# A change to a kernel

A Trainium2 kernel in raw Bass. Each change is traced through the code before it is run; then its result is given, and at the end why.

## The inputs

The reference program's inputs, by name, type and shape:

~~~text
x: float32 [16, 64, 512]
ctx_4096: float32 [16, 64, 512]
mask_BxSxS2_ff0: float32 [16, 64, 64]
g_xattn: float32 [2]
g_ffn: float32 [2]
L0_xattn_Wq: float32 [64, 64]
L0_xattn_bq: float32 [64]
L0_xattn_Wk: float32 [64, 64]
L0_xattn_bk: float32 [64]
L0_xattn_Wv: float32 [64, 64]
L0_xattn_bv: float32 [64]
L0_xattn_Wo: float32 [64, 64]
L0_xattn_bo: float32 [64]
L0_ffn_W_base: float32 [512, 512]
L0_ffn_b_base: float32 [512]
L0_ffn_W_router: float32 [8, 512]
L0_ffn_lora_A: float32 [8, 16, 512]
L0_ffn_lora_B: float32 [8, 512, 16]
L1_xattn_wq: float32 [512, 4096]
L1_xattn_wk: float32 [512, 1024]
L1_xattn_wv: float32 [512, 1024]
L1_xattn_wo: float32 [4096, 512]
L1_ffn_gate_qweight: int32 [64, 1376]
L1_ffn_gate_scales: float32 [4, 1376]
L1_ffn_gate_qzeros: int32 [4, 172]
L1_ffn_gate_g_idx: int32 [512]
L1_ffn_up_qweight: int32 [64, 1376]
L1_ffn_up_scales: float32 [4, 1376]
L1_ffn_up_qzeros: int32 [4, 172]
L1_ffn_up_g_idx: int32 [512]
L1_ffn_down_qweight: int32 [172, 512]
L1_ffn_down_scales: float32 [10, 512]
L1_ffn_down_qzeros: int32 [10, 64]
L1_ffn_down_g_idx: int32 [1376]
~~~

## The kernel

This version passes the check below. Parts that the changes do not touch are left out, as marked.

~~~python
from contextlib import ExitStack
import numpy as np
import concourse.bass as bass
from concourse import mybir
F32 = mybir.dt.float32
F32R = mybir.dt.float32r
I32 = mybir.dt.int32
U32 = mybir.dt.uint32
ALU = mybir.AluOpType
ACT = mybir.ActivationFunctionType
AX = mybir.AxisListType
P = 128
B, C, D = 16, 64, 512
TOK = B * C
NT = TOK // P
BT = P // C
DC = D // P
HALF = 512
NHALF = TOK // HALF
TPH = HALF // P
EPS = 1e-5
# ... lines 22 to 27 left out
NE, RANK = 8, 16
LORA_SCALE = 32.0 / 16.0
NQ, NKV, DK = 32, 8, 128
GRP = NQ // NKV
PIECES = 6
INTER, PACK, BITS = 1376, 8, 4
NTI = -(-INTER // P)
GK, GD = D // 128, INTER // 128
MATS = (("gate", D, INTER, GK), ("up", D, INTER, GK), ("down", INTER, D, GD))
QCOLS = 344
QPIECES = INTER // QCOLS
WIDE_UNITS = 2 * DC * QPIECES
Q_UNITS = WIDE_UNITS + NTI
# ... lines 41 to 46 stand in the diff
def carve(buf, *parts):
    views, at = {}, 0
    for name, length in parts:
        views[name] = buf[:, at:at + length]
# ... lines 51 to 53 left out
def build_program(nc, a, out):
    with ExitStack() as top:
        def sbuf(ctx, name, shape, dt=F32):
            return ctx.enter_context(nc.sbuf_tensor(name, shape, dt))
        ps = top.enter_context(nc.psum_tensor("ps", [P, 8, 512], F32))
        x = sbuf(top, "x", [P, NT, D])
        ident = sbuf(top, "ident", [P, P])
        gate = sbuf(top, "gate", [P, 4])
        stats = sbuf(top, "stats", [P, NT, 6])
        mv = sbuf(top, "mv", [P, NT, 2])
        veps = sbuf(top, "veps", [P, NT])
# ... lines 65 to 67 left out
        g["piece_landed"] = [top.enter_context(nc.semaphore(f"piece_landed{i}")) for i in range(2)]
        g["nib"] = sbuf(top, "nib", [P, 1], I32)
        for name in ("wdh_ready", "wdl_ready", "hh_ready", "hl_ready"):
            g[name] = top.enter_context(nc.semaphore(name))
        g["iota"] = sbuf(top, "iota", [P, NE])
        for name in ("high_ready", "low_ready", "lora_landed", "tables_stored"):
            g[name] = top.enter_context(nc.semaphore(name))
        g["table_landed"] = top.enter_context(nc.semaphore("table_landed"))
        g["table_wide"] = nc.dram_tensor("table_wide", (2 * GK * QPIECES, 2 * QCOLS), F32).ap()
        g["table_down"] = nc.dram_tensor("table_down", (GD, 2 * D), F32).ap()
        g["w_wide"] = nc.dram_tensor("w_wide", (2 * DC * P, INTER), F32).ap()
        g["w_down"] = nc.dram_tensor("w_down", (INTER, D), F32).ap()
        g["w_stored"] = [top.enter_context(nc.semaphore(f"w_stored{i}")) for i in range(2)]
# ... lines 81 to 89 left out
        for name in ("n1", "n2", "n3"):
            g[name] = norm_sems(lambda sem_name: top.enter_context(nc.semaphore(sem_name)), name)
        g["wf_landed"] = [top.enter_context(nc.semaphore(f"wf_landed{i}")) for i in range(4)]
        for name in ("wide_high", "wide_low"):
            g[name] = top.enter_context(nc.semaphore(name))
        with ExitStack() as first:
# ... lines 96 to 102 left out
            views = carve(shared, ("wb_raw", DC * D), ("la_raw", DC * (NE * RANK + NE)), ("lb", D), ("bb", D),
                          ("table", 2 * INTER), ("zu", INTER), ("zq", INTER // PACK), ("group", 3 * Q_CHUNKS))
            g["wb_raw"] = views["wb_raw"].rearrange("p (c n) -> p c n", c=DC)
            g["la_raw"] = views["la_raw"].rearrange("p (c n) -> p c n", c=DC)
            for name in ("lb", "bb", "table"):
                g[name] = views[name]
            for name in ("zu", "zq"):
                g[name] = views[name].bitcast(I32)
            g["group"] = views["group"].rearrange("p (k n) -> p k n", k=3)
# ... lines 112 to 117 stand in the diff
            rotary_attention(nc, a, g)
        with ExitStack() as last:
            g["h"] = sbuf(last, "h", [P, NTI, TOK])
            g["wd"] = sbuf(last, "wd", [P, NTI, D])
            for name, cols in (("hh", TOK), ("hl", TOK), ("wdh", D), ("wdl", D)):
                g[name] = sbuf(last, name, [P, 2, cols], F32R)
            gate_up(nc, a, g)
            down(nc, a, g, out)
WK, Q01, Q23, WV, O01, O23 = range(PIECES)
# ... lines 127 to 130 left out
    if piece in (WK, WV):
        return buf[:, 0:DC * DK].rearrange("p (c n) -> p c n", c=DC)
    if piece in (Q01, Q23):
# ... lines 134 to 136 left out
    if piece in (WK, WV):
        return g["wkv" + part][:, 0 if piece == WK else 1, :, :]
    if piece in (Q01, Q23):
# ... lines 140 to 143 left out
def load_piece(sp, a, g, pair, odd, piece, first=False):
    if not first:
        sp.wait_ge(g["low_ready"], piece_number(pair, odd, piece) - 1)
    dst = stage_view(g, piece)
    landed = g["piece_landed"][piece % 2]
    kv, w = 2 * pair + odd, 2 * DK
    if piece in (WK, WV):
        src = a["wk" if piece == WK else "wv"].rearrange("(c p) n -> p c n", p=P)[:, :, bass.ds(kv * DK, DK)]
    elif piece in (Q01, Q23):
# ... lines 153 to 155 left out
    sp.dma_start(dst, src).then_inc(landed, 16)
def landed_count(pair, odd, piece):
    return 16 * (PIECES // 2 * (2 * pair + odd) + piece // 2 + 1)
def high_piece(act, g, pair, odd, piece):
    act.wait_ge(g["piece_landed"][piece % 2], landed_count(pair, odd, piece))
    act.activation(piece_view(g, odd, piece, "h"), stage_view(g, piece), ACT.Copy).then_inc(g["high_ready"], 1)
def low_piece(pool, g, pair, odd, piece):
    pool.wait_ge(g["high_ready"], piece_number(pair, odd, piece) + 1)
    pool.tensor_tensor(piece_view(g, odd, piece, "l"), stage_view(g, piece),
                       piece_view(g, odd, piece, "h").bitcast(F32), ALU.subtract).then_inc(g["low_ready"], 1)
def windowed_attention(nc, a, g):
    ps, x, ident, gate = g["ps"], g["x"], g["ident"], g["gate"]
    stats, mv, veps, rstd, mhalf = g["stats"], g["mv"], g["veps"], g["rstd"], g["mhalf"]
    with ExitStack() as ctx:
        def sb(name, shape, dt=F32):
            return ctx.enter_context(nc.sbuf_tensor(name, shape, dt))
        def sem(name):
            return ctx.enter_context(nc.semaphore(name))
# ... lines 174 to 182 left out
        xn = sb("xn", [P, 2, D])
# ... lines 184 to 206 left out
        var_ready = sem("var_ready")
        rstd_ready = sem("rstd_ready")
# ... lines 209 to 228 left out
        out_done = sem("out_done")
        x_ready = sem("x_ready")
        st = stat_sems(sem)
        n1 = g["n1"]
        aggr_done = sem("next_rows_aggr")
# ... lines 234 to 269 left out
        def _(pool):
# ... lines 271 to 274 left out
            def scale_of_rows(i):
                pool.wait_ge(var_ready, i + 1)
                pool.tensor_tensor(rstd[:, i:i + 1], veps[:, i:i + 1], mhalf[:, i:i + 1], ALU.pow).then_inc(rstd_ready, 1)
            def next_scales(first, last, groups):
                pool.wait_ge(next_var, groups)
                pool.tensor_tensor(rstd[:, first:last], veps[:, first:last], mhalf[:, first:last], ALU.pow).then_inc(next_rstd, 1)
# ... lines 281 to 613 left out
    return {n: sem(f"next_{n}") for n in ("sums_done",)}
def row_sums(dve, g, st, i):
    dve.bn_stats(g["stats"][:, i, :], g["x"][:, i, :]).then_inc(st["sums_done"], 1)
def norm_rows(dve, g, n, xn, i):
    if i >= 2:
        dve.wait_ge(n["xt_done"], i - 1)
    dve.tensor_scalar(xn[:, i % 2, :], g["x"][:, i, :], g["mv"][:, i, 0:1], g["rstd"][:, i:i + 1],
                      ALU.subtract, ALU.mult).then_inc(n["xn_ready"], 1)
def norm_turn(pe, g, n, xn, banks, i):
    pe.wait_ge(n["xn_ready"], i + 1)
    if i >= len(banks):
        pe.wait_ge(n["xl_ready"], i - len(banks) + 1)
    for c in range(DC):
        last = pe.transpose(g["ps"][:, banks[i % len(banks)], c * P:(c + 1) * P], xn[:, i % 2, c * P:(c + 1) * P], g["ident"][:, :])
    last.then_inc(n["xt_done"], 1)
# ... lines 629 to 632 left out
def norm_low(dve, g, n, banks, i):
    dve.wait_ge(n["xh_ready"], i + 1)
    t = slice(i * P, (i + 1) * P)
    dve.tensor_tensor(g["xl"][:, :, t], g["ps"][:, banks[i % len(banks)], :].rearrange("p (c t) -> p c t", c=DC),
                      g["xh"][:, :, t].bitcast(F32), ALU.subtract).then_inc(n["xl_ready"], 1)
def three_passes(pe, dst, lhs, rhs, chunks, first=True, final=True):
    for c in range(chunks):
        (lh, ll), (rh, rl) = lhs(c), rhs(c)
        pe.matmul(dst, lh, rh, start=(first and c == 0), stop=False)
        pe.matmul(dst, lh, rl, start=False, stop=False)
        last = pe.matmul(dst, ll, rh, start=False, stop=(final and c == chunks - 1))
    return last
def lora_loads(sp, a, g):
# ... lines 646 to 650 left out
    sp.dma_start(g["lb"], a["lora_B"]).then_inc(landed, 16)
# ... lines 652 to 654 left out
LORA_LOADS = 7
# ... lines 656 to 670 left out
def unpack_zeros(dve, g, link):
# ... lines 672 to 681 left out
    dve.tensor_scalar(table[down, D:2 * D], zu[down, 0:D], 1.0, None, ALU.add).then_inc(g["tables_stored"], 1)
# ... lines 683 to 688 left out
        last = dve.scalar_tensor_tensor(f[:, part], t[:, part], float(groups), s4[:, part], ALU.mult, ALU.add)
    link(last)
    for part, groups in ((slice(0, 2 * DC), GK), (slice(2 * DC, Q_CHUNKS), GD)):
        last = dve.tensor_scalar(t[:, part], f[:, part], float(groups - 1), 0.0, ALU.min, ALU.max)
# ... lines 693 to 739 left out
def multiply_scales(pool, g, u):
# ... lines 741 to 743 left out
    pool.tensor_tensor(w, w, g["sz"][0:rows, u % 2, 0:cols], ALU.mult).then_inc(g["w_ready"], 1)
def store_weights(sp, g, u):
    rows, cols = unit_shape(u)
    if u < WIDE_UNITS:
        chunk, q = u // QPIECES, u % QPIECES
        dst = g["w_wide"][chunk * P:chunk * P + rows, q * QCOLS:(q + 1) * QCOLS]
    else:
        r0 = (u - WIDE_UNITS) * P
        dst = g["w_down"][r0:r0 + rows, :]
    sp.wait_ge(g["w_ready"], u + 1)
    sp.dma_start(dst, g["dq"][0:rows, u % 2, 0:cols]).then_inc(g["w_stored"][u % 2], 16)
def routed_lora(nc, a, g):
    ps, x, ident, gate = g["ps"], g["x"], g["ident"], g["gate"]
    ER = NE * RANK
    with ExitStack() as ctx:
        def sb(name, shape, dt=F32):
            return ctx.enter_context(nc.sbuf_tensor(name, shape, dt))
        def sem(name):
            return ctx.enter_context(nc.semaphore("b_" + name))
        xn = sb("b_xn", [P, 2, D])
# ... lines 764 to 769 left out
        hT = sb("hT", [P, TOK])
        lg = sb("lg", [P, NT, NE])
# ... lines 772 to 774 left out
        dl = sb("dl", [P, NT])
        e2 = sb("e2", [P, NT])
        den = sb("den", [P, NT])
        w1 = sb("w1", [P, NT])
# ... lines 779 to 786 stand in the diff
        wh_ready = sem("wh_ready")
        wl_ready = sem("wl_ready")
        gb_ready = sem("gb_ready")
        xb_ready = sem("xb_ready")
        step = sem("step")
        n = g["n1"]
        n2 = g["n2"]
        sums_done = sem("sums_done")
        aggr_done = sem("aggr_done")
        var_ready = sem("var_ready")
        rstd_ready = sem("rstd_ready")
        c_landed = [sem(f"c_landed{i}") for i in range(C_RING)]
        ch_ready = sem("ch_ready")
        cl_ready = sem("cl_ready")
        small_done = sem("small_done")
        small_ready = sem("small_ready")
# ... lines 803 to 806 left out
        wx_ready = sem("wx_ready")
        wxT_done = sem("wxT_done")
        hw_ready = sem("hw_ready")
        out_done = sem("out_done")
# ... lines 811 to 822 stand in the diff
                  .then_inc(g["tables_stored"], 16)
                sp.dma_start(g["table_down"], g["table"][DOWN_ROW:DOWN_ROW + GD, 0:2 * D]).then_inc(g["tables_stored"], 16)
            for u in range(DC * NHALF):
                c, h = u % DC, u // DC
                if u >= C_RING:
                    sp.wait_ge(cl_ready, u - C_RING + 1)
                sp.dma_start(c_raw[:, u % C_RING, :], cT[:, c, h * HALF:(h + 1) * HALF]).then_inc(c_landed[u % C_RING], 16)
# ... lines 830 to 835 left out
        def _(pool):
            pool.wait_ge(g["lora_landed"], 16 * LORA_LOADS)
# ... lines 838 to 843 left out
            def bias_added(i):
                pool.wait_ge(n["xn_ready"], i + 1)
                pool.tensor_tensor(x[:, i, :], x[:, i, :], gb[:, :], ALU.add).then_inc(xb_ready, 1)
            def low_context(u):
                c, h = u % DC, u // DC
                t = slice(h * HALF, (h + 1) * HALF)
                pool.wait_ge(ch_ready, u + 1)
                pool.tensor_tensor(cl[:, c, t], c_raw[:, u % C_RING, :], ch[:, c, t].bitcast(F32), ALU.subtract)\
                    .then_inc(cl_ready, 1)
            def scale_of_rows(i):
                pool.wait_ge(var_ready, i + 1)
                pool.tensor_tensor(g["rstd"][:, i:i + 1], g["veps"][:, i:i + 1], g["mhalf"][:, i:i + 1], ALU.pow)\
                    .then_inc(rstd_ready, 1)
# ... lines 857 to 875 stand in the diff
            act.activation(lah[:, :, :], la_raw[:, :, :], ACT.Copy).then_inc(wh_ready, 1)
            norm_high(act, g, n, XT, NT - 1)
            act.activation(wbh[:, :, :], wb_raw[:, :, :], ACT.Copy).then_inc(wh_ready, 1)
            high_piece(act, g, 0, 0, WK)
            high_piece(act, g, 0, 0, Q01)
            def high_context(u):
                c, h = u % DC, u // DC
                act.wait_ge(c_landed[u % C_RING], 16 * (u // C_RING + 1))
                act.activation(ch[:, c, h * HALF:(h + 1) * HALF], c_raw[:, u % C_RING, :], ACT.Copy).then_inc(ch_ready, 1)
            for h in range(NHALF):
                act.wait_ge(small_done, h + 1)
                act.activation(lgT[:, h * HALF:(h + 1) * HALF], ps[0:NE, SMALL[h], :], ACT.Copy).then_inc(small_ready, 1)
                high_context(h)
            for h in range(NHALF):
                act.wait_ge(small_done, NHALF + h + 1)
                act.activation(hT[:, h * HALF:(h + 1) * HALF], ps[:, SMALL[h], :], ACT.Copy).then_inc(small_ready, 1)
# ... lines 892 to 902 stand in the diff
        def _(dve):
            norm_rows(dve, g, n, xn, NT - 1)
            norm_low(dve, g, n, XT, NT - 1)
            chain = [0]
            def link(ins):
                chain[0] += 1
                ins.then_inc(step, 1)
                dve.wait_ge(step, chain[0])
# ... lines 911 to 923 left out
            link(dve.tensor_scalar(den[:, :], e2[:, :], 1.0, None, ALU.add))
            link(dve.reciprocal(w1[:, :], den[:, :]))
            link(dve.tensor_tensor(w2[:, :], w1[:, :], e2[:, :], ALU.mult))
            for i in range(NT):
                dve.tensor_scalar(wa[:, i, :], iota[:, :], idxf[:, i, 0:1], w1[:, i:i + 1], ALU.is_equal, ALU.mult)
# ... lines 929 to 968 stand in the diff
            pe.wait_ge(wl_ready, 1)
            def small(part, h):
                cols = slice(ER, ER + NE) if part == 0 else slice(0, ER)
                t = slice(h * HALF, (h + 1) * HALF)
                if part == 0:
                    pe.wait_ge(n["xl_ready"], TPH * (h + 1))
                else:
                    pe.wait_ge(small_ready, h + 1)
                three_passes(pe, ps[0:cols.stop - cols.start, SMALL[h], :], lambda c: (lah[:, c, cols], lal[:, c, cols]),
                             lambda c: (g["xh"][:, c, t], g["xl"][:, c, t]), DC).then_inc(small_done, 1)
# ... lines 979 to 981 left out
            pe.wait_ge(small_ready, NHALF)
            for i in range(NT):
                last = pe.transpose(ps[:, LG, NE * i:NE * i + NE], lgT[:, i * P:(i + 1) * P], ident[0:NE, 0:NE])
            last.then_inc(lg_done, 1)
            small(1, 1)
            def base(i):
                t = slice(i * P, (i + 1) * P)
                if i >= 5:
# ... lines 990 to 1013 stand in the diff
    SCALE = float(np.float32(1.0) / np.sqrt(np.float32(DK)))
    NROT = 1 + GRP
    HP = GRP // 2
    GROUPS = HP * BT
    PACK2 = 2 * C
    KEYS = GROUPS * C
    PAIRS, SLOTS2, STEPS2 = NKV // 2, 2 * NHALF, 2 * NHALF * TPH
    HEAD = 5
    BODY = range(HEAD, HEAD + STEPS2)
    PIECE_AT = {1: WK, 2: Q01, 3: Q23, 4: WV, 5: O01, 6: O23}
    ROTARY_OF = {0: (0, 1), 1: (2, 3), 2: (4,), 3: ()}
    BANK_OF = (0, 1, 0, 1, 0)
# ... lines 1026 to 1031 left out
        piece = PIECE_AT.get(c % NT)
# ... lines 1033 to 1038 left out
        return n - 1 if 1 <= n <= Q_UNITS else None
    with ExitStack() as ctx:
        def sb(name, shape, dt=F32):
            return ctx.enter_context(nc.sbuf_tensor(name, shape, dt))
# ... lines 1043 to 1049 stand in the diff
        n3 = g["n3"]
        rows_aggr = sem("rows_aggr")
        rows_var = sem("rows_var")
        rows_rstd = sem("rows_rstd")
        XT3 = (0, 1)
        v = sb("v", [P, NT, DK])
        mask = sb("mask", [P, NT, BT * C])
        xn = sb("c_xn", [P, 2, D])
        s, pr = (xn[:, j, :].rearrange("p (b k) -> p b k", b=2) for j in range(2))
# ... lines 1059 to 1070 left out
        oh = sb("oh", [P, 2, GRP * P], F32R)
        ol = sb("ol", [P, 2, GRP * P], F32R)
        n = g["n2"]
        st = stat_sems(sem)
# ... lines 1075 to 1084 stand in the diff
        sc_done = sem("sc_done")
        masked = sem("masked")
        min_ready = sem("min_ready")
        exp_ready = sem("exp_ready")
# ... lines 1089 to 1095 left out
        x_ready = sem("x_ready")
        PROJ = (0, 1)
        SC, TR, PV, WO = 2, 3, (4, 5), (6, 7)
        XT = (2, 3, 6, 7)
        weighted_sum = ps[:, PV[0]:PV[1] + 1, 0:KEYS].rearrange("p k (h q) -> p k h q", h=GRP)
        def by_batch(buf, c):
            return buf[:, c % 2, :].rearrange("p (h k q) -> p k h q", h=GRP, k=BT)
        def value_banks(b, sl):
            return (PV[0], PV[1]) if sl == 0 and isinstance(b, int) and b == 0 else (PROJ[1], PROJ[1])
# ... lines 1105 to 1111 stand in the diff
                                 a["mask"].rearrange("(i b) q k -> b q i k", b=BT)[k]).then_inc(loaded, 16)
            load_packed(sp, a, g, 0)
            load_packed(sp, a, g, 1)
            def load_number(k):
                if k < PIECES * NKV:
                    load_piece(sp, a, g, k // (2 * PIECES), k // PIECES % 2, k % PIECES)
            for k in (O23, PIECES + WK, PIECES + Q01):
                load_number(k)
            def step(b, c, last=False):
                n = step_number(b, c)
                due = piece_due(c, last)
                if due:
                    piece, db, odd = due
                    load_number(PIECES * (2 * (b + db) + odd) + piece + 2)
                u = unit_at(n)
                if u is not None:
                    if 2 <= u + 2 < Q_UNITS:
                        load_packed(sp, a, g, u + 2)
                    store_weights(sp, g, u)
                if last and c == NT:
                    sp.wait_ge(g["low_ready"], PIECES * NKV)
                    for i in range(2):
                        sp.wait_ge(g["w_stored"][i], 16 * len(range(i, Q_UNITS, 2)))
                    for k in range(4):
                        load_wide(sp, g, k)
# ... lines 1137 to 1144 left out
        def _(pool):
# ... lines 1146 to 1149 left out
            def rotary_sum(b, sl, p):
                r = NROT * sl + p
                h = sl % NHALF
                pool.wait_ge(rope_a, SLOTS2 * NROT * b + r + 1)
                if sl >= 1:
                    pool.wait_ge(sc_done, STEPS2 * b + max(TPH * (sl - 1), 1))
# ... lines 1156 to 1162 left out
            def step(b, c, last=False):
                sl, j = c // TPH, c % TPH
                if projecting(c, last):
                    for p in ROTARY_OF[j]:
                        rotary_sum(b, sl + 1, p)
                due = piece_due(c, last)
                if due:
                    piece, db, odd = due
                    low_piece(pool, g, b + db, odd, piece)
                u = unit_at(step_number(b, c))
                if u is not None:
                    subtract_zeros(pool, g, u)
                    multiply_scales(pool, g, u)
                    if u + 2 < Q_UNITS:
                        gather_scales(pool, g, u + 2)
                if last and 0 <= c - NT - 4 < 4:
                    low_wide(pool, g, c - NT - 4)
                if last and 0 <= c - NT - 3 < EARLY:
                    rows_scale(c - NT - 3, c - NT - 2, c - NT - 2)
# ... lines 1182 to 1196 left out
        def _(act):
            def high_part(b, piece, odd):
                before = SLOTS2 * b + NHALF * odd
                if piece == WK:
                    act.wait_ge(proj_done, NROT * (before - 1) + 1)
                elif piece == Q01:
                    act.wait_ge(proj_done, NROT * (before - 1) + 3)
                elif piece == Q23:
                    act.wait_ge(proj_done, NROT * before)
                elif piece == WV:
                    act.wait_ge(vproj_done, before)
# ... lines 1208 to 1210 left out
            def values_out(b, sl):
                act.wait_ge(vproj_done, SLOTS2 * b + sl + 1)
# ... lines 1213 to 1215 left out
            def values(b, sl):
                h = sl % NHALF
                act.wait_ge(vtr_done, SLOTS2 * b + sl + 1)
                if sl >= NHALF:
                    act.wait_ge(pv_done, step_number(b, TPH * (sl - 1)))
                act.activation(v[:, h * TPH:(h + 1) * TPH, :],
                               ps[:, value_banks(b, sl)[1], :].rearrange("p (i d) -> p i d", i=TPH),
                               ACT.Copy).then_inc(v_ready, 1)
# ... lines 1224 to 1248 left out
            def step(b, c, last=False):
# ... lines 1250 to 1267 left out
                if u is not None:
                    weights_to_float(act, g, u)
                if last and 0 <= c - NT - 4 < 4:
                    act.wait_ge(proj_done, NROT * SLOTS2 * PAIRS)
                    high_wide(act, g, c - NT - 4)
                if last and 0 <= c - NT - 5 < EARLY:
# ... lines 1274 to 1282 stand in the diff
                step(0, c)
            for b in range(PAIRS - 1):
                for c in BODY:
                    step(b, c)
            for c in BODY:
                step(PAIRS - 1, c, last=True)
        @block.vector
        def _(dve):
            def rotary(b, sl, p):
                r = NROT * sl + p
                count = NROT * SLOTS2 * b + r
                bank = ps[:, PROJ[BANK_OF[p]], :].rearrange("p (b t) -> p b t", t=C)
                dve.wait_ge(proj_done, count + 1)
                if r >= 2:
                    dve.wait_ge(rope_ready, count - 1)
                A = ra[:, r % 2, :].rearrange("p (b t) -> p b t", t=C)
                R_ = rb[:, r % 2, :].rearrange("p (b t) -> p b t", t=C)
                nb = HALF // C
                hd = DK // 2
                dve.tensor_tensor(A, bank, cs[:, 0, :].unsqueeze(1).broadcast_to([P, nb, C]), ALU.mult)
                dve.tensor_tensor(R_[0:hd], bank[hd:DK], cs[0:hd, 1, :].unsqueeze(1).broadcast_to([hd, nb, C]), ALU.mult)
                dve.tensor_tensor(R_[hd:DK], bank[0:hd], cs[hd:DK, 1, :].unsqueeze(1).broadcast_to([hd, nb, C]), ALU.mult)\
                   .then_inc(rope_a, 1)
# ... lines 1306 to 1326 left out
            def rows_variance(first, last, groups):
                dve.wait_ge(st["sums_done"], last)
# ... lines 1329 to 1332 left out
                dve.tensor_scalar(g["veps"][:, first:last], g["mv"][:, first:last, 1], EPS, None, ALU.add).then_inc(rows_var, 1)
            def add(b, c, last):
                i, m = c % NT, step_number(b, c)
                dve.wait_ge(wo_done, m + 1)
                dve.scalar_tensor_tensor(x[:, i, :], ps[:, WO[c % 2], :], gate[:, 1:2], x[:, i, :], ALU.mult, ALU.add)\
                   .then_inc(x_ready, 1)
                if last and c >= NT:
                    dve.wait_ge(x_ready, m + 1)
                    row_sums(dve, g, st, i)
                    if i < EARLY:
                        rows_variance(i, i + 1, i + 1)
            def step(b, c, last=False):
                sl, j = c // TPH, c % TPH
                if tile_exists(c, last):
                    minimum(b, c)
                u = unit_at(step_number(b, c))
                units = ROTARY_OF[j] if projecting(c, last) else ()
                for p in units[:1]:
                    rotary(b, sl + 1, p)
                if tile_exists(c - 3, last):
                    add(b, c - 3, last)
                if tile_exists(c - 2, last):
                    low_out(b, c - 2)
                if tile_exists(c, last):
                    one_over_sums(b, c)
                for p in units[1:]:
                    rotary(b, sl + 1, p)
                if u is not None and u + 1 < Q_UNITS:
                    unpack_weights(dve, g, u + 1)
                if last and c == NT + 4:
                    dve.wait_ge(g["w_ready"], Q_UNITS)
                if last and 0 <= c - NT - 4 < EARLY:
                    dve.wait_ge(rows_rstd, c - NT - 3)
# ... lines 1366 to 1383 stand in the diff
                for c in BODY:
                    step(b, c)
            for c in BODY:
                step(PAIRS - 1, c, last=True)
            rows_variance(EARLY, NT, EARLY + 1)
        @block.tensor
        def _(pe):
            def project(b, sl, p):
                h = sl % NHALF
                count = NROT * (SLOTS2 * b + sl)
                t = slice(h * HALF, (h + 1) * HALF)
                dst = ps[:, PROJ[BANK_OF[p]], :]
                if p == 0 and sl >= 1:
                    pe.wait_ge(rope_a, count)
                elif p == 1 and sl >= 1:
                    pe.wait_ge(v_ready, SLOTS2 * b + sl)
                elif p >= 2:
                    pe.wait_ge(rope_a, count + p - 1)
                pieces = PIECES * (2 * b + sl // NHALF)
                if p == 0:
                    pe.wait_ge(low_ready, pieces + WK + 1)
                    last = three_passes(pe, dst, lambda k: (wkvh[:, 0, k, :], wkvl[:, 0, k, :]),
                                        lambda k: (ch[:, k, t], cl[:, k, t]), DC)
                else:
                    pe.wait_ge(low_ready, pieces + (Q01 if p <= 2 else Q23) + 1)
                    cols = slice((p - 1) * DK, p * DK)
                    last = three_passes(pe, dst, lambda k: (wqh[:, k, cols], wql[:, k, cols]),
                                        lambda k: (g["xh"][:, k, t], g["xl"][:, k, t]), DC)
                last.then_inc(proj_done, 1)
            def project_v(b, sl):
                h = sl % NHALF
                t = slice(h * HALF, (h + 1) * HALF)
                if sl >= 1:
                    pe.wait_ge(rope_a, NROT * (SLOTS2 * b + sl) + 4)
                pe.wait_ge(low_ready, PIECES * (2 * b + sl // NHALF) + WV + 1)
                three_passes(pe, ps[:, value_banks(b, sl)[0], :], lambda k: (wkvh[:, 1, k, :], wkvl[:, 1, k, :]),
                             lambda k: (ch[:, k, t], cl[:, k, t]), DC).then_inc(vproj_done, 1)
            def turn_v(b, sl):
                pe.wait_ge(vT_ready, SLOTS2 * b + sl + 1)
                for i in range(TPH):
                    last = pe.transpose(ps[:, value_banks(b, sl)[1], i * P:(i + 1) * P], vT[:, i * P:(i + 1) * P], ident[:, :])
                last.then_inc(vtr_done, 1)
            def scores(b, c):
                m, i = step_number(b, c), c % NT
                if c % TPH == 0:
                    pe.wait_ge(rope_ready, NROT * (SLOTS2 * b + c // TPH + 1))
                if c >= 1:
                    pe.wait_ge(masked, m)
                dst = ps[:, SC, 0:KEYS]
# ... lines 1433 to 1439 left out
            def turn(b, c):
# ... lines 1441 to 1444 left out
                dst = ps[:, TR, 0:KEYS]
# ... lines 1446 to 1448 left out
            def weighted(b, c):
# ... lines 1450 to 1453 left out
                if c % TPH == 0:
                    pe.wait_ge(v_ready, SLOTS2 * b + c // TPH + 1)
# ... lines 1456 to 1459 left out
            def project_out(b, c):
                m, head = step_number(b, c), c // NT
                if c % NT == 0:
                    pe.wait_ge(low_ready, PIECES * (2 * b + head) + O23 + 1)
                pe.wait_ge(ol_ready, m + 1)
                if c >= 2:
                    pe.wait_ge(x_ready, m - 1)
# ... lines 1467 to 1476 stand in the diff
                    project(b, sl + 1, p)
                if tile_exists(c - 3, last):
                    project_out(b, c - 3)
                if tile_exists(c - 2, last):
                    weighted(b, c - 2)
                for p in units[1:]:
                    project(b, sl + 1, p)
                if more and j == 2:
                    project_v(b, sl + 1)
                if more and j == 3:
                    turn_v(b, sl + 1)
                if tile_exists(c + 1, last):
                    scores(b, c + 1)
                if last and c == NT + 5:
                    pe.wait_ge(rope_a, NROT * SLOTS2 * PAIRS)
# ... lines 1492 to 1510 stand in the diff
                    step(b, c)
            for c in BODY:
                step(PAIRS - 1, c, last=True)
def wide_view(buf, k):
    return buf[:, k % 4, :].rearrange("p (c n) -> p c n", c=DC)[:, :, 0:inner(k // 2)]
def load_wide(sp, g, k):
    t, m = k // 2, k % 2
    wide = g["w_wide"].rearrange("(m c p) n -> m p c n", m=2, c=DC)
# ... lines 1519 to 1528 left out
def gate_up(nc, a, g):
    ps, x, ident, gate, h, wd = g["ps"], g["x"], g["ident"], g["gate"], g["h"], g["wd"]
    with ExitStack() as ctx:
        def sb(name, shape, dt=F32):
            return ctx.enter_context(nc.sbuf_tensor(name, shape, dt))
        def sem(name):
            return ctx.enter_context(nc.semaphore("d_" + name))
        xn = sb("d_xn", [P, 2, D])
# ... lines 1537 to 1540 left out
        step = sem("step")
# ... lines 1542 to 1545 left out
        XT = (4, 5, 6, 7)
# ... lines 1547 to 1566 left out
        def _(act):
# ... lines 1568 to 1572 left out
            for t in range(NTI):
# ... lines 1574 to 1582 left out
                if t == 2:
                    act.wait_ge(wd_landed, 32)
                    act.wait_ge(h_ready, NHALF)
                    down_high(act, g, 0)
        @block.vector
        def _(dve):
            chain = [0]
            def link(ins):
                chain[0] += 1
                ins.then_inc(step, 1)
                dve.wait_ge(step, chain[0])
# ... lines 1594 to 1599 left out
            for t in range(NTI):
                w = inner(t)
                for hf in range(NHALF):
# ... lines 1603 to 1605 left out
                    dve.scalar_tensor_tensor(h[0:w, t, hf * HALF:(hf + 1) * HALF], sg[0:w, hf, :], 0.5, ps[0:w, gu_bank(t, hf, 1), :],
                                             ALU.mult, ALU.mult).then_inc(h_ready, 1)
# ... lines 1608 to 1610 left out
        def _(pe):
            def products(t, hf, m):
# ... lines 1613 to 1617 left out
                three_passes(pe, ps[0:w, gu_bank(t, hf, m), :], lambda c: (wide_view(wh, k)[:, c, :], wide_view(wl, k)[:, c, :]),
                             lambda c: (g["xh"][:, c, tok], g["xl"][:, c, tok]), DC).then_inc(gu_done, 1)
# ... lines 1620 to 1645 left out
def down(nc, a, g, out):
    ps, x, gate, h, wd = g["ps"], g["x"], g["gate"], g["h"], g["wd"]
    with ExitStack() as ctx:
        def sb(name, shape, dt=F32):
            return ctx.enter_context(nc.sbuf_tensor(name, shape, dt))
        def sem(name):
            return ctx.enter_context(nc.semaphore("e_" + name))
# ... lines 1653 to 1656 left out
        out_done = sem("out_done")
# ... lines 1658 to 1686 left out
        def _(pe):
            for t in range(NTI):
# ... lines 1689 to 1691 left out
                for i in range(NT):
                    tok = slice(i * P, (i + 1) * P)
                    last = three_passes(pe, ps[:, i, :], lambda c: (hh[0:w, t % 2, tok], hl[0:w, t % 2, tok]),
                                        lambda c: (wdh[0:w, t % 2, :], wdl[0:w, t % 2, :]), 1,
                                        first=(t == 0), final=(t == NTI - 1))
# ... lines 1697 to 1701 left out
def constants():
# ... lines 1703 to 1707 left out
    rope = np.concatenate([np.concatenate([cos, cos]), np.concatenate([-sin, sin])], axis=1)
    ch = np.arange(P)
# ... lines 1710 to 1763 left out
~~~

## The check

Each version is built for the chip and then run in the instruction-level simulator with its race detector on. The run must end, and the outputs must be finite and agree with the reference within bounds. A version can fail by a data race, a semaphore race, a deadlock, NaN or inf, wrong values, a read of memory that it has not written, or a refusal by the build. The simulator fills memory that was never written with NaN and refuses most reads of bytes that still belong to an earlier tile.

## Change 1, to the kernel above

~~~diff
--- before.py
+++ after.py
@@ -41,6 +41,7 @@
 Q_CHUNKS = 2 * DC + NTI
 C_RING = 4
 EARLY = 5
+LORA_ROWS = 6
 DOWN_ROW = 32
 def inner(t):
     return min(P, INTER - P * t)
@@ -112,6 +113,9 @@
             windowed_attention(nc, a, g)
             for name in ("ch", "cl"):
                 g[name] = sbuf(first, name, [P, DC, TOK], F32R)
+            g["cs"] = sbuf(first, "cs", [P, 2, C])
+            for name in ("proj_done", "vproj_done"):
+                g[name] = first.enter_context(nc.semaphore(name))
             for part in ("h", "l"):
                 g["wkv" + part] = sbuf(first, "wkv" + part, [P, 2, DC, DK], F32R)
             routed_lora(nc, a, g)
@@ -779,8 +783,8 @@
         w2 = sb("w2", [P, NT])
         wa = sb("wa", [P, NT, NE])
         wc = sb("wc", [P, NT, NE])
-        wx = sb("wx", [P, 2, ER])
-        hwT = sb("hwT", [P, 2, P])
+        wx = sb("wx", [P, NT, ER])
+        hwT = sb("hwT", [P, TOK])
         c_raw = sb("c_raw", [P, C_RING, HALF])
         ch, cl = g["ch"], g["cl"]
         wb_raw, la_raw, lb, bb, iota = (g[name] for name in ("wb_raw", "la_raw", "lb", "bb", "iota"))
@@ -811,12 +815,13 @@
         x_ready = sem("x_ready")
         XT = (0, 1)
         SMALL = (2, 3)
-        LG, WX, OUT = 4, 5, (6, 7, 0, 1, 4)
+        LG, WX, OUT = 4, 5, (0, 1, 6, 7, 4)
         XT2 = SMALL
         block = ctx.enter_context(nc.Block())
         @block.sync
         def _(sp):
             cT = a["ctxT"].rearrange("(c p) t -> p c t", p=P)
+            sp.dma_start(g["cs"][:, :, :], a["rope"].rearrange("p (a t) -> p a t", a=2)).then_inc(g["lora_landed"], 16)
             def store_tables():
                 sp.wait_ge(g["tables_stored"], 1)
                 sp.dma_start(g["table_wide"].rearrange("(r q) n -> r (q n)", q=QPIECES), g["table"][0:2 * GK, :])\
@@ -857,19 +862,27 @@
             low_context(0)
             low_context(1)
             pool.wait_ge(gb_ready, 1)
-            pool.wait_ge(wx_ready, 1)
+            pool.wait_ge(wx_ready, NHALF)
             bias_added(0)
             bias_added(1)
-            for i in range(2, NT):
+            low_context(2)
+            bias_added(2)
+            low_context(3)
+            bias_added(3)
+            scale_of_rows(0)
+            low_piece(pool, g, 0, 0, Q23)
+            scale_of_rows(1)
+            bias_added(4)
+            bias_added(5)
+            low_piece(pool, g, 0, 0, WV)
+            scale_of_rows(2)
+            bias_added(6)
+            scale_of_rows(3)
+            bias_added(7)
+            for i in range(4, NT):
                 low_context(i)
-                bias_added(i)
-                if i - 2 < EARLY:
-                    scale_of_rows(i - 2)
-            low_piece(pool, g, 0, 0, Q23)
-            low_piece(pool, g, 0, 0, WV)
+                scale_of_rows(i)
             pool.wait_ge(g["tables_stored"], 33)
-            for i in range(EARLY, NT):
-                scale_of_rows(i)
         @block.scalar
         def _(act):
             act.wait_ge(g["lora_landed"], 16 * LORA_LOADS)
@@ -892,11 +905,13 @@
             act.wait_ge(diff_ready, 1)
             act.activation(e2[:, :], dl[:, :], ACT.Exp).then_inc(e2_ready, 1)
             act.activation(gb[:, :], bb[:, :], ACT.Copy, scale=gate[:, 2:3]).then_inc(gb_ready, 1)
-            for u in range(NHALF, DC * NHALF):
+            for u in range(NHALF, 6):
                 high_context(u)
-            for i in range(EARLY):
-                if i < 2:
-                    high_piece(act, g, 0, 0, (Q23, WV)[i])
+            high_piece(act, g, 0, 0, Q23)
+            high_piece(act, g, 0, 0, WV)
+            for u in range(6, DC * NHALF):
+                high_context(u)
+            for i in range(LORA_ROWS):
                 act.wait_ge(out_done, i + 1)
                 norm_high(act, g, n2, XT2, i)
         @block.vector
@@ -929,40 +944,38 @@
                 last = dve.tensor_scalar(wc[:, i, :], iota[:, :], idxf[:, i, 1:2], w2[:, i:i + 1], ALU.is_equal, ALU.mult)
             link(last)
             link(dve.tensor_tensor(wa[:, :, :], wa[:, :, :], wc[:, :, :], ALU.add))
-            def widen(i):
-                if i >= 2:
-                    dve.wait_ge(wxT_done, i - 1)
-                dve.tensor_scalar(wx[:, i % 2, :].rearrange("p (e r) -> p e r", e=NE),
-                                  wa[:, i, :].unsqueeze(2).broadcast_to([P, NE, RANK]), LORA_SCALE, None, ALU.mult)\
+            for h in range(NHALF):
+                tiles = slice(h * TPH, (h + 1) * TPH)
+                dve.tensor_scalar(wx[:, tiles, :].rearrange("p i (e r) -> p i e r", e=NE),
+                                  wa[:, tiles, :].unsqueeze(3).broadcast_to([P, TPH, NE, RANK]), LORA_SCALE, None, ALU.mult)\
                    .then_inc(wx_ready, 1)
-            widen(0)
-            dve.wait_ge(small_ready, 2 * NHALF)
-            for i in range(NT + 1):
-                if i + 1 < NT:
-                    widen(i + 1)
-                if i < NT:
-                    dve.wait_ge(wxT_done, i + 1)
-                    if i >= 2:
-                        dve.wait_ge(out_done, i - 1)
-                    dve.tensor_tensor(hwT[:, i % 2, :], ps[:, WX, 0:P], hT[:, i * P:(i + 1) * P], ALU.mult)\
-                       .then_inc(hw_ready, 1)
-                if i >= 1:
-                    j = i - 1
-                    dve.wait_ge(out_done, i)
-                    dve.wait_ge(xb_ready, i)
-                    dve.scalar_tensor_tensor(x[:, j, :], ps[:, OUT[j % 5], :], gate[:, 2:3], x[:, j, :], ALU.mult, ALU.add)\
-                       .then_inc(x_ready, 1)
-                    dve.wait_ge(x_ready, i)
-                    dve.bn_stats(g["stats"][:, j, :], x[:, j, :]).then_inc(sums_done, 1)
-                    dve.wait_ge(sums_done, i)
-                    dve.bn_aggr(g["mv"][:, j, :], g["stats"][:, j, :]).then_inc(aggr_done, 1)
-                    dve.wait_ge(aggr_done, i)
-                    dve.tensor_scalar(g["veps"][:, j:j + 1], g["mv"][:, j, 1:2], EPS, None, ALU.add).then_inc(var_ready, 1)
-                if 0 <= i - 2 < EARLY:
-                    dve.wait_ge(rstd_ready, i - 1)
-                    norm_rows(dve, g, n2, xn, i - 2)
-                if 0 <= i - 4 < EARLY:
-                    norm_low(dve, g, n2, XT2, i - 4)
+            def weighted_hidden(h):
+                dve.wait_ge(wxT_done, h + 1)
+                dve.wait_ge(small_ready, NHALF + h + 1)
+                t = slice(h * HALF, (h + 1) * HALF)
+                dve.tensor_tensor(hwT[:, t], ps[:, WX, :], hT[:, t], ALU.mult).then_inc(hw_ready, 1)
+            def add(j):
+                dve.wait_ge(out_done, j + 1)
+                dve.wait_ge(xb_ready, j + 1)
+                dve.scalar_tensor_tensor(x[:, j, :], ps[:, OUT[j % 5], :], gate[:, 2:3], x[:, j, :], ALU.mult, ALU.add)\
+                   .then_inc(x_ready, 1)
+                dve.wait_ge(x_ready, j + 1)
+                dve.bn_stats(g["stats"][:, j, :], x[:, j, :]).then_inc(sums_done, 1)
+                dve.wait_ge(sums_done, j + 1)
+                dve.bn_aggr(g["mv"][:, j, :], g["stats"][:, j, :]).then_inc(aggr_done, 1)
+                dve.wait_ge(aggr_done, j + 1)
+                dve.tensor_scalar(g["veps"][:, j:j + 1], g["mv"][:, j, 1:2], EPS, None, ALU.add).then_inc(var_ready, 1)
+            weighted_hidden(0)
+            for i in range(NT):
+                add(i)
+                if 0 <= i - 1 < LORA_ROWS:
+                    dve.wait_ge(rstd_ready, i)
+                    norm_rows(dve, g, n2, xn, i - 1)
+                if 0 <= i - 3 < LORA_ROWS:
+                    norm_low(dve, g, n2, XT2, i - 3)
+                if i == 1:
+                    weighted_hidden(1)
+            norm_low(dve, g, n2, XT2, LORA_ROWS - 1)
         @block.tensor
         def _(pe):
             norm_turn(pe, g, n, xn, XT, NT - 1)
@@ -990,24 +1003,52 @@
                     pe.wait_ge(x_ready, i - 4)
                 three_passes(pe, ps[:, OUT[i % 5], :], lambda c: (g["xh"][:, c, t], g["xl"][:, c, t]),
                              lambda c: (wbh[:, c, :], wbl[:, c, :]), DC, final=False)
+            def weights_turned(h):
+                pe.wait_ge(wx_ready, h + 1)
+                if h >= 1:
+                    pe.wait_ge(hw_ready, h)
+                for j in range(TPH):
+                    last = pe.transpose(ps[:, WX, j * P:(j + 1) * P], wx[:, h * TPH + j, :], ident[:, :])
+                last.then_inc(wxT_done, 1)
             def experts(i):
-                pe.wait_ge(wx_ready, i + 1)
-                if i >= 1:
-                    pe.wait_ge(hw_ready, i)
-                pe.transpose(ps[:, WX, 0:P], wx[:, i % 2, :], ident[:, :]).then_inc(wxT_done, 1)
-                if i >= 1 and i + 3 < NT:
-                    base(i + 3)
-                pe.wait_ge(hw_ready, i + 1)
-                pe.matmul(ps[:, OUT[i % 5], :], hwT[:, i % 2, :], lb[:, :], start=False, stop=True).then_inc(out_done, 1)
+                pe.wait_ge(hw_ready, i // TPH + 1)
+                pe.matmul(ps[:, OUT[i % 5], :], hwT[:, i * P:(i + 1) * P], lb[:, :], start=False, stop=True).then_inc(out_done, 1)
+            def rows_turned(i):
+                norm_turn(pe, g, n2, xn, XT2, i)
             pe.wait_ge(wl_ready, 2)
             for i in range(4):
                 base(i)
-            for i in range(NT):
-                experts(i)
-                if i == 3:
-                    pe.wait_ge(small_ready, 2 * NHALF)
-                if 0 <= i - 3 < EARLY:
-                    norm_turn(pe, g, n2, xn, XT2, i - 3)
+            weights_turned(0)
+            base(4)
+            experts(0)
+            experts(1)
+            base(5)
+            weights_turned(1)
+            experts(2)
+            experts(3)
+            pe.wait_ge(small_ready, 2 * NHALF)
+            rows_turned(0)
+            base(6)
+            experts(4)
+            experts(5)
+            rows_turned(1)
+            base(7)
+            rows_turned(2)
+            experts(6)
+            experts(7)
+            rows_turned(3)
+            rows_turned(4)
+            pe.wait_ge(cl_ready, DC)
+            pe.wait_ge(x_ready, 6)
+            project_context(pe, g, 0, ps[:, KV_BANKS[0], :], 0, WK).then_inc(g["proj_done"], 1)
+            rows_turned(5)
+            project_context(pe, g, 1, ps[:, KV_BANKS[1], :], 0, WV).then_inc(g["vproj_done"], 1)
+KV_BANKS = (0, 4)
+def project_context(pe, g, which, dst, h, piece):
+    t = slice(h * HALF, (h + 1) * HALF)
+    pe.wait_ge(g["low_ready"], piece + 1)
+    return three_passes(pe, dst, lambda k: (g["wkvh"][:, which, k, :], g["wkvl"][:, which, k, :]),
+                        lambda k: (g["ch"][:, k, t], g["cl"][:, k, t]), DC)
 def rotary_attention(nc, a, g):
     ps, x, ident, gate = g["ps"], g["x"], g["ident"], g["gate"]
     wqh, wql, wkvh, wkvl = g["wqh"], g["wql"], g["wkvh"], g["wkvl"]
@@ -1043,7 +1084,7 @@
         def sem(name):
             return ctx.enter_context(nc.semaphore("c_" + name))
         ch, cl = g["ch"], g["cl"]
-        cs = sb("cs", [P, 2, C])
+        cs = g["cs"]
         woh = g["woh"] = sb("woh", [P, 2, GRP, D], F32R)
         wol = g["wol"] = sb("wol", [P, 2, GRP, D], F32R)
         wf, wh, wl = g["wf"], g["wqh"], g["wql"]
@@ -1075,10 +1116,9 @@
         low_ready = g["low_ready"]
         qT, kT, vT, ra, rb = (g[name] for name in ("qT", "kT", "vT", "ra", "rb"))
         loaded = sem("loaded")
-        proj_done = sem("proj_done")
+        proj_done, vproj_done = g["proj_done"], g["vproj_done"]
         rope_a = sem("rope_a")
         rope_ready = sem("rope_ready")
-        vproj_done = sem("vproj_done")
         vT_ready = sem("vT_ready")
         vtr_done = sem("vtr_done")
         v_ready = sem("v_ready")
@@ -1105,7 +1145,6 @@
         block = ctx.enter_context(nc.Block())
         @block.sync
         def _(sp):
-            sp.dma_start(cs[:, :, :], a["rope"].rearrange("p (a t) -> p a t", a=2)).then_inc(loaded, 16)
             for r in range(2):
                 for k in range(BT):
                     sp.dma_start(mask[r * C:(r + 1) * C, :, k * C:(k + 1) * C],
@@ -1274,9 +1313,9 @@
                     act.wait_ge(proj_done, NROT * SLOTS2 * PAIRS)
                     norm_high(act, g, n3, XT3, c - NT - 5)
             values_out(0, 0)
-            for i in range(EARLY, NT):
+            values(0, 0)
+            for i in range(LORA_ROWS, NT):
                 norm_high(act, g, n, XT, i)
-            values(0, 0)
             high_piece(act, g, 0, 0, O01)
             high_piece(act, g, 0, 0, O23)
             for c in range(HEAD):
@@ -1366,18 +1405,18 @@
                     norm_rows(dve, g, n3, xn3, c - NT - 4)
                 if last and 0 <= c - NT - 6 < EARLY:
                     norm_low(dve, g, n3, XT3, c - NT - 6)
-            norm_rows(dve, g, n, xn, EARLY)
-            norm_rows(dve, g, n, xn, EARLY + 1)
-            dve.wait_ge(loaded, 16 * (1 + 2 * BT))
+            dve.wait_ge(g["lora_landed"], 16 * (LORA_LOADS + 1))
             rotary(0, 0, 0)
-            norm_low(dve, g, n, XT, EARLY)
-            norm_rows(dve, g, n, xn, EARLY + 2)
-            norm_low(dve, g, n, XT, EARLY + 1)
+            norm_rows(dve, g, n, xn, LORA_ROWS)
+            norm_rows(dve, g, n, xn, LORA_ROWS + 1)
             rotary(0, 0, 1)
-            norm_low(dve, g, n, XT, EARLY + 2)
-            for p in range(2, NROT):
-                rotary(0, 0, p)
+            norm_low(dve, g, n, XT, LORA_ROWS)
+            rotary(0, 0, 2)
+            norm_low(dve, g, n, XT, LORA_ROWS + 1)
+            rotary(0, 0, 3)
+            rotary(0, 0, 4)
             unpack_weights(dve, g, 0)
+            dve.wait_ge(loaded, 16 * 2 * BT)
             for c in range(HEAD):
                 step(0, c)
             for b in range(PAIRS - 1):
@@ -1467,10 +1506,11 @@
                 three_passes(pe, ps[:, WO[c % 2], :],
                              lambda h: (oh[:, c % 2, h * P:(h + 1) * P], ol[:, c % 2, h * P:(h + 1) * P]),
                              lambda h: (woh[:, head % 2, h, :], wol[:, head % 2, h, :]), GRP).then_inc(wo_done, 1)
-            def step(b, c, last=False):
+            def step(b, c, last=False, units=None):
                 sl, j = c // TPH, c % TPH
                 more = projecting(c, last)
-                units = ROTARY_OF[j] if more else ()
+                if units is None:
+                    units = ROTARY_OF[j] if more else ()
                 if tile_exists(c - 2, last):
                     turn(b, c - 2)
                 for p in units[:1]:
@@ -1492,19 +1532,18 @@
                     pe.wait_ge(v_ready, SLOTS2 * PAIRS)
                 if last and 0 <= c - NT - 5 < EARLY:
                     norm_turn(pe, g, n3, xn3, XT3, c - NT - 5)
-            project(0, 0, 0)
-            norm_turn(pe, g, n, xn, XT, EARLY)
             project(0, 0, 1)
-            norm_turn(pe, g, n, xn, XT, EARLY + 1)
-            project_v(0, 0)
-            norm_turn(pe, g, n, xn, XT, EARLY + 2)
+            turn_v(0, 0)
+            norm_turn(pe, g, n, xn, XT, LORA_ROWS)
             project(0, 0, 2)
-            turn_v(0, 0)
+            norm_turn(pe, g, n, xn, XT, LORA_ROWS + 1)
             project(0, 0, 3)
             project(0, 0, 4)
+            project(0, 1, 0)
             pe.wait_ge(n["xl_ready"], NT)
             scores(0, 0)
-            for c in range(HEAD):
+            step(0, 0, units=ROTARY_OF[0][1:])
+            for c in range(1, HEAD):
                 step(0, c)
             for b in range(PAIRS - 1):
                 for c in BODY:
~~~

### Trace

1. The diff in order, without judgement:
   - New `LORA_ROWS = 6`.
   - `cs`, `proj_done` and `vproj_done` move from `rotary_attention` to the `first` scope.
   - `wx` becomes `[P, NT, ER]` and `hwT` becomes `[P, TOK]`.
   - `OUT` becomes (0,1,6,7,4).
   - The sync queue of `routed_lora` first loads `cs`, incrementing `lora_landed`.
   - Pool interleaves bias, context, scale and piece work differently.
   - Act moves the Q23 and WV high pieces and handles 6 rows.
   - DVE widens by halves and adds rows in a new loop.
   - PE turns weights by halves, turns six rows, and adds two `project_context` calls on banks 0 and 4.
   - `rotary_attention` loses the `cs` load, the first K projection and `project_v(0, 0)`. Its startup order and the `loaded` count change.

2. Shapes and space. `wx` grows from 1024 to 4096 bytes per partition, `hwT` from 1024 to 4096, and `cs` adds 512 during the LoRA phase. The allocation lines are partly left out, so no total can be formed. The widening views have three free dims: out `[P,4,8,16]`, in `wa[:, tiles, :].unsqueeze(3)` broadcast to the same. It is VectorE on SBUF. `hwT[:, t]` is 512 columns against `ps[:, WX, :]`, one bank, with one PSUM input.

3. Can banks collide on PE? `base(4)` writes bank 4, which held `LG`. It follows `weights_turned(0)`, whose wait on `wx_ready` 1 comes after DVE's use of the logits. `base(5)` writes bank 0 after `x_ready` 1, `base(6)` bank 1 after 2, `base(7)` bank 6 after 3. Row 2 sits in OUT[2] = 6, so the counts fit the new order. `weights_turned(1)` rewrites bank 5 after `hw_ready` 1. `rows_turned(0)` uses bank 2 after `small_ready` 4. Rows 0 and 5 were in bank 0 and row 4 in bank 4, and `pe.wait_ge(x_ready, 6)` covers both context projections. No collision here.

4. Can the LoRA phase deadlock?
   - First trips: `weighted_hidden(0)` needs `wxT_done` 1 and `small_ready` 3. `add(0)` needs `out_done` 1 and `xb_ready` 1, and pool gets there after `gb_ready` and `wx_ready` 2. `base(5)` needs only `x_ready` 1. `add(1)` and `norm_rows(0)` precede `weighted_hidden(1)`, and `experts(1)` precedes `weights_turned(1)`.
   - Pool: `low_context(2)` and `(3)` need `ch_ready` 3 and 4, which Act produces in u = 2..5. Loads u = 4, 5 need `cl_ready` 1, 2. Loads u = 6, 7 need 3, 4, and both come before pool waits for Q23. `scale_of_rows(1)` follows the Q23 piece, which Act makes after u = 5.
   - Middle: `norm_rows(3)` needs `rstd_ready` 4 and `xt_done` 2. `rows_turned(1)` follows `experts(5)`, which needs only `hw_ready` 2. `norm_low(1)` needs `xh_ready` 2.
   - Last: `rows_turned(5)` needs `xn_ready` 6 and `xl_ready` 4, reached at i = 6 and i = 7. The tail `norm_low(5)` needs `xh_ready` 6. The WV projection needs `low_ready` 4, from pool before its last loop. No cycle.

5. Are context halves ready for `project_context`? With u = c + 4h, half 0 is u = 0..3, and `cl_ready` ≥ `DC` = 4 covers them; each low follows its high. Weights: `low_ready` 1 for WK and 4 for WV. Closed.

6. Rotary startup. `proj_done` is 1 from bank 0, which is `PROJ[BANK_OF[0]]`; `vproj_done` is 1 from bank 4, which is `value_banks(0,0)[0]`. PE then runs project 1, `turn_v` (after `values_out`), turn 6, project 2 (`rope_a` 1), turn 7, projects 3 and 4 (`rope_a` 2 and 3), then `project(0,1,0)` after `rope_a` 5. DVE interleaves norm rows 6, 7 and rotaries in the matching order: rotary 2 needs project 2, which needs turn 6, fed by `norm_rows(6)` before it. Act's `values(0, 0)` now precedes `norm_high(6)`; `turn_v` also precedes turn 6. `step(0, 0, units=(1,))` then runs `project(0,1,1)`, after `v_ready` 1. Rows 6 and 7 use banks 6 and 7. `proj_done` 6 is still the second K projection. No deadlock.

7. `loaded` now counts 2·BT = 4 mask DMAs, 64 in all, and DVE waits `16 * 2 * BT` before the first `minimum`. `cs` is first read by `rotary(0, 0, 0)` after `lora_landed` 16·8 = 128, the total with the new load. That reader is covered.

8. Who else waits on `lora_landed`? Pool: `pool.wait_ge(g["lora_landed"], 16 * LORA_LOADS)`. Act: `act.wait_ge(g["lora_landed"], 16 * LORA_LOADS)`. Both ask for 7·16 = 112 and both are in the block in which sync now issues an eighth DMA on that semaphore. Can the eighth supply part of the 112? The sync queue starts with `sp.dma_start(g["cs"]...).then_inc(g["lora_landed"], 16)`, with no wait printed before it. With the eighth landed and one of the seven missing, the count is 112 too.

9. Does anything force the seven to have landed before the `cs` load is issued? The body of `lora_loads` and its call site are partly left out. The printed first waits on these loads are exactly Act's and pool's opening ones. A block boundary orders instruction streams, but an issued DMA whose semaphore nobody waited for may still be in flight. Issue on one queue gives no help: the Trainium skill's DMA page says completion is not FIFO per issuing engine and that two in-flight DMAs sharing a semaphore can satisfy a wait early. The `cs` transfer is 128 rows of 512 bytes, far smaller than `wb_raw` or `la_raw`. So the wait for 112 can be met by different sets of increments, and Act's conversion of `la_raw` could then read unlanded bytes. An earlier unseen full wait would close it, but then the two opening waits would be redundant.

10. Weighing. Banks, counts and order in steps 3 to 7 close. The remaining fault is the shared `lora_landed`: total-count waits are sound for one final total, and the change leaves two waits at 112 under a total of 128 with no printed order between the eighth load and the first seven. A detector of ambiguous waits should report it before values matter. The forecast is a semaphore race; the doubt rests on left-out lines of the window phase.

Verdict before the run: it fails with a semaphore race (chance of passing: 24 in 100).

### Result

The version failed with a semaphore race.

~~~text
SemaphoreRace: SP (I-2035) increments semaphore 108:lora_landed from 112 to 128 and is not ordered after Pool (I-2060)'s wait for it >= 112, which can be met by SP (I-71) (incremented it to 16), SP (I-72) (incremented it to 32), SP (I-73) (incremented it to 48), SP (I-74) (incremented it to 64), SP (I-75) (incremented it to 80), SP (I-76) (incremented it to 96), SP (I-77) (incremented it to 112) and also by SP (I-72) (incremented it to 32), SP (I-73) (incremented it to 48), SP (I-74) (incremented it to 64), SP (I-75) (incremented it to 80), SP (I-76) (incremented it to 96), SP (I-77) (incremented it to 112) and this update: on hardware the wait may pass after either.
~~~

## Trying a fix

Step 8 found this fault. The eighth increment, SP (I-2035), takes `lora_landed` from 112 to 128 and can replace I-71's in Pool (I-2060)'s wait for 112; Act's wait has the same form. Giving the `cs` load its own semaphore cures both and the DVE wait too.

~~~diff
--- before.py
+++ after.py
@@ -115,5 +115,5 @@
                 g[name] = sbuf(first, name, [P, DC, TOK], F32R)
             g["cs"] = sbuf(first, "cs", [P, 2, C])
-            for name in ("proj_done", "vproj_done"):
+            for name in ("proj_done", "vproj_done", "cs_landed"):
                 g[name] = first.enter_context(nc.semaphore(name))
             for part in ("h", "l"):
@@ -822,5 +822,5 @@
         def _(sp):
             cT = a["ctxT"].rearrange("(c p) t -> p c t", p=P)
-            sp.dma_start(g["cs"][:, :, :], a["rope"].rearrange("p (a t) -> p a t", a=2)).then_inc(g["lora_landed"], 16)
+            sp.dma_start(g["cs"][:, :, :], a["rope"].rearrange("p (a t) -> p a t", a=2)).then_inc(g["cs_landed"], 16)
             def store_tables():
                 sp.wait_ge(g["tables_stored"], 1)
@@ -1406,5 +1406,5 @@
                 if last and 0 <= c - NT - 6 < EARLY:
                     norm_low(dve, g, n3, XT3, c - NT - 6)
-            dve.wait_ge(g["lora_landed"], 16 * (LORA_LOADS + 1))
+            dve.wait_ge(g["cs_landed"], 16)
             rotary(0, 0, 0)
             norm_rows(dve, g, n, xn, LORA_ROWS)
~~~

`lora_landed` again ends at 112 from its seven loads, so the waits of Pool and Act have one meaning. `cs_landed` receives only 16, and `rotary(0, 0, 0)` waits for all of it. No queue gains a wait, so no new deadlock arises. One more semaphore is live through both phases, likely within the 256 on the core, of which some are reserved. The larger risk is a second fault in the reordered phases, such as left-out piece loads, which the early stop hid. Chance of passing: 83 in 100.

The patched version passed the check.

The pass confirms that the race on `lora_landed` is gone and that the check finds no second fault behind it; the patched version was not run on a chip. The patch cures the fault at the price of one semaphore, and no queue gains a wait. The cause's "and the DVE wait too" is false: DVE's wait for 128 asked for the final total, so it was sound, and it changes only because the load moved.

## Why change 1 failed

The deciding rule is the message's: a wait must not be meetable by different sets of increments. An increment outside the counted set that is large enough to stand in for a counted one is safe only when it is ordered after the wait, or after the increments that the wait counted. Before the change no such increment existed: `lora_landed` had seven loads, and both waits asked for their full total.

On a chip the early pass is possible: the Trainium skill's DMA page says that completion is not FIFO per issuing engine and that a shared semaphore can fill from a later DMA. Pool or Act could then use LoRA data that has not landed. Such an early pass on hardware was not run.

The trace in hindsight. Steps 8 and 9 decided it. Step 2, "The widening views have three free dims", is sound by count: `[P,4,8,16]`. Step 3's "after `x_ready` 1", 2 and 3 recount correctly from `i - 4`. Step 7's 64 and 128 hold, with BT = 2. One detail of step 4 is false: it has `xn_ready` 6 and `xl_ready` 4 "reached at i = 6 and i = 7". At i = 6 DVE runs `norm_rows(5)`, which gives `xn_ready` 6, and then `norm_low(3)`, which gives `xl_ready` 4, so both are reached at i = 6. The earlier arrival leaves its conclusion of no cycle unchanged.

Step 9 rested on the left-out `lora_loads` call site; the message settles that doubt, since one of the two sets it lists does without the first load. The patched version keeps the hunks of steps 3 to 6, so their closures on banks and deadlock agree with its pass; step 2's unformed space total is settled too, since both versions were built.

To carry over. When a change adds an increment to a semaphore that already has waits, check for each wait that does not count it that the new increment is ordered after the wait or after the increments that the wait counts; otherwise, if it is large enough, it can stand in for a missing one, and giving it its own semaphore is one cure.
